# Thinning of cross-engine waits around the gate, normalisation and output-store stages, with a pre-credited semaphore for the output buffer

A Trainium2 kernel in raw Bass, reviewed for correctness before it was run.

## The reference

~~~python
import numpy as np
import jax
import jax.numpy as jnp
def _softmax(x, axis=-1):
    return jax.nn.softmax(x, axis=axis)
def _gelu(x):
    return jax.nn.gelu(x, approximate=True)
def _silu(x):
    return jax.nn.silu(x)
def _sigmoid(x):
    return jax.nn.sigmoid(x)
def _layernorm(x, axis=-1, eps=1e-05):
    m = jnp.mean(x, axis=axis, keepdims=True)
    v = jnp.var(x, axis=axis, keepdims=True)
    return (x - m) / jnp.sqrt(v + eps)
def _scatter_add(tgt, idx, src, axis=0):
    return tgt.at[idx].add(src)
def _segment_sum(src, seg, n):
    return jax.ops.segment_sum(src, seg, n)
kernel_name = 'mk_adj_resnorm_d1_adj_r2_cbbc6d'
def setup_inputs(seed: int=0):
    np.random.seed(seed)
    _w = jnp.asarray
    def _rec_inputs():
        import jax
        import jax.numpy as jnp
        _gk = jax.random.key(seed)
        x = 7.22e-05 + 1 * jax.random.normal(jax.random.fold_in(_gk, 1), (8, 1024, 128), jnp.float32)
        _a = jax.random.bernoulli(jax.random.fold_in(_gk, 2), 0.015625, (8, 1024, 1024))
        _a = jnp.logical_or(_a, jnp.swapaxes(_a, -1, -2))
        _a = jnp.logical_or(_a, jnp.eye(1024, dtype=bool))
        _af = _a.astype(jnp.float32)
        adj = _af
        return (x, adj)
    x, adj = _rec_inputs()
    def _L0_gnn_setup():
        import jax, jax.numpy as jnp
        import numpy as np
        from jax import lax
        DIM = 128
        EPS = 1e-05
        def _bn(h, g, b, m, v):
            scale = g / jnp.sqrt(v + EPS)
            return h * scale[None, :, None] + (b - m * scale)[None, :, None]
        def _conv1d(h, w, pad):
            return lax.conv_general_dilated(h, w, window_strides=(1,), padding=[(pad, pad)], dimension_numbers=('NCH', 'OIH', 'NCH'))
        key = jax.random.key(seed)
        ks = jax.random.split(key, 16)
        bs, n, d = (16, 1024, DIM)
        s = 0.05
        return {'x': jax.random.normal(ks[0], (bs, n, d), jnp.float32), 'mask': jnp.ones((bs, n, n), jnp.float32), 'w_se': jax.random.normal(ks[1], (3, d), jnp.float32) * s, 'b_se': jnp.zeros((3,), jnp.float32), 'conv1_w': jax.random.normal(ks[2], (d, d, 1), jnp.float32) * s, 'bn1_g': jnp.ones((d,), jnp.float32), 'bn1_b': jnp.zeros((d,), jnp.float32), 'bn1_m': jnp.zeros((d,), jnp.float32), 'bn1_v': jnp.ones((d,), jnp.float32), 'conv2_w': jax.random.normal(ks[3], (d, d, 17), jnp.float32) * s, 'bn2_g': jnp.ones((d,), jnp.float32), 'bn2_b': jnp.zeros((d,), jnp.float32), 'bn2_m': jnp.zeros((d,), jnp.float32), 'bn2_v': jnp.ones((d,), jnp.float32), 'w_msg': jax.random.normal(ks[4], (d, d), jnp.float32) * s, 'b_msg': jnp.zeros((d,), jnp.float32), 'w_ih': jax.random.normal(ks[5], (3 * d, 2 * d), jnp.float32) * s, 'b_ih': jnp.zeros((3 * d,), jnp.float32), 'w_hh': jax.random.normal(ks[6], (3 * d, d), jnp.float32) * s, 'b_hh': jnp.zeros((3 * d,), jnp.float32)}
    _L0_gnn_all = _L0_gnn_setup()
    _L0_gnn_in = {k: v for k, v in _L0_gnn_all.items() if k in ('w_se', 'b_se', 'conv1_w', 'bn1_g', 'bn1_b', 'bn1_m', 'bn1_v', 'conv2_w', 'bn2_g', 'bn2_b', 'bn2_m', 'bn2_v', 'w_msg', 'b_msg', 'w_ih', 'b_ih', 'w_hh', 'b_hh')}
    del _L0_gnn_all
    return {'x': x, 'adj': adj, 'L0_gnn_w_se': _L0_gnn_in['w_se'], 'L0_gnn_b_se': _L0_gnn_in['b_se'], 'L0_gnn_conv1_w': _L0_gnn_in['conv1_w'], 'L0_gnn_bn1_g': _L0_gnn_in['bn1_g'], 'L0_gnn_bn1_b': _L0_gnn_in['bn1_b'], 'L0_gnn_bn1_m': _L0_gnn_in['bn1_m'], 'L0_gnn_bn1_v': _L0_gnn_in['bn1_v'], 'L0_gnn_conv2_w': _L0_gnn_in['conv2_w'], 'L0_gnn_bn2_g': _L0_gnn_in['bn2_g'], 'L0_gnn_bn2_b': _L0_gnn_in['bn2_b'], 'L0_gnn_bn2_m': _L0_gnn_in['bn2_m'], 'L0_gnn_bn2_v': _L0_gnn_in['bn2_v'], 'L0_gnn_w_msg': _L0_gnn_in['w_msg'], 'L0_gnn_b_msg': _L0_gnn_in['b_msg'], 'L0_gnn_w_ih': _L0_gnn_in['w_ih'], 'L0_gnn_b_ih': _L0_gnn_in['b_ih'], 'L0_gnn_w_hh': _L0_gnn_in['w_hh'], 'L0_gnn_b_hh': _L0_gnn_in['b_hh']}
def reference(x, adj, L0_gnn_w_se, L0_gnn_b_se, L0_gnn_conv1_w, L0_gnn_bn1_g, L0_gnn_bn1_b, L0_gnn_bn1_m, L0_gnn_bn1_v, L0_gnn_conv2_w, L0_gnn_bn2_g, L0_gnn_bn2_b, L0_gnn_bn2_m, L0_gnn_bn2_v, L0_gnn_w_msg, L0_gnn_b_msg, L0_gnn_w_ih, L0_gnn_b_ih, L0_gnn_w_hh, L0_gnn_b_hh):
    import jax
    import jax.numpy as jnp
    def _L0_gnn_ref(x, mask, w_se, b_se, conv1_w, bn1_g, bn1_b, bn1_m, bn1_v, conv2_w, bn2_g, bn2_b, bn2_m, bn2_v, w_msg, b_msg, w_ih, b_ih, w_hh, b_hh):
        import jax, jax.numpy as jnp
        import numpy as np
        from jax import lax
        DIM = 128
        EPS = 1e-05
        def _bn(h, g, b, m, v):
            scale = g / jnp.sqrt(v + EPS)
            return h * scale[None, :, None] + (b - m * scale)[None, :, None]
        def _conv1d(h, w, pad):
            return lax.conv_general_dilated(h, w, window_strides=(1,), padding=[(pad, pad)], dimension_numbers=('NCH', 'OIH', 'NCH'))
        d = x.shape[-1]
        xc = jnp.transpose(x, (0, 2, 1))
        h = _bn(_conv1d(xc, conv1_w, 0), bn1_g, bn1_b, bn1_m, bn1_v)
        h = jax.nn.relu(h)
        h = _bn(_conv1d(h, conv2_w, 8), bn2_g, bn2_b, bn2_m, bn2_v)
        x_conv = jnp.transpose(jax.nn.relu(h + xc), (0, 2, 1))
        s = x @ w_se.T + b_se
        sq = jnp.sum(s * s, axis=-1)
        dist = sq[:, :, None] + sq[:, None, :] - 2.0 * jnp.einsum('bnd,bmd->bnm', s, s)
        A = jnp.exp(-dist) * mask
        msg = jax.nn.relu(x @ w_msg.T + b_msg)
        x_nmp = jnp.einsum('bnm,bmd->bnd', A, msg)
        x_in = jnp.concatenate([x_conv, x_nmp], axis=-1)
        gi = x_in @ w_ih.T + b_ih
        gh = x @ w_hh.T + b_hh
        gi_r, gi_z, gi_n = (gi[..., :d], gi[..., d:2 * d], gi[..., 2 * d:])
        gh_r, gh_z, gh_n = (gh[..., :d], gh[..., d:2 * d], gh[..., 2 * d:])
        r = jax.nn.sigmoid(gi_r + gh_r)
        z = jax.nn.sigmoid(gi_z + gh_z)
        nn_ = jnp.tanh(gi_n + r * gh_n)
        return (1.0 - z) * nn_ + z * x
    x = _layernorm(x + _L0_gnn_ref(x, adj, L0_gnn_w_se, L0_gnn_b_se, L0_gnn_conv1_w, L0_gnn_bn1_g, L0_gnn_bn1_b, L0_gnn_bn1_m, L0_gnn_bn1_v, L0_gnn_conv2_w, L0_gnn_bn2_g, L0_gnn_bn2_b, L0_gnn_bn2_m, L0_gnn_bn2_v, L0_gnn_w_msg, L0_gnn_b_msg, L0_gnn_w_ih, L0_gnn_b_ih, L0_gnn_w_hh, L0_gnn_b_hh), axis=-1)
    return x
_drawn_inputs = setup_inputs
def setup_inputs(seed=0):
    import zlib
    import numpy as np
    out = dict(_drawn_inputs(seed))
    spreads = {'L0_gnn_b_se': (0.0, 0.8),
     'L0_gnn_bn1_g': (1.0, 0.6),
     'L0_gnn_bn1_b': (0.0, 0.56),
     'L0_gnn_bn1_m': (0.0, 0.496),
     'L0_gnn_bn1_v': (1.0, 0.6),
     'L0_gnn_bn2_g': (1.0, 0.6),
     'L0_gnn_bn2_b': (0.0, 0.8),
     'L0_gnn_bn2_m': (0.0, 0.794),
     'L0_gnn_bn2_v': (1.0, 0.6),
     'L0_gnn_b_msg': (0.0, 0.1),
     'L0_gnn_b_ih': (0.0, 0.312),
     'L0_gnn_b_hh': (0.0, 0.424)}
    factors = {}
    for name, (base, spread) in spreads.items():
        noise = np.random.default_rng([zlib.crc32(name.encode()), seed]).standard_normal(out[name].shape)
        drawn = base * np.exp(spread * noise) if base else spread * noise
        out[name] = jnp.asarray(drawn.astype(out[name].dtype))
    for name, factor in factors.items():
        out[name] = (out[name] * factor).astype(out[name].dtype)
    return out
~~~

## The kernel before

This version passed the check below.

~~~python
from contextlib import ExitStack
import concourse.bass as bass
from concourse import mybir
F32 = mybir.dt.float32
F32R = mybir.dt.float32r
ALU = mybir.AluOpType
ACT = mybir.ActivationFunctionType
AX = mybir.AxisListType
P = 128
TAPS = 17
PAD = TAPS // 2
EPS = 1e-5
KROWS = 16
ROFF = 32
SOFF = 4
BANK = 512
W_C1 = 0
W_MSG = W_C1 + P
W_SE = W_MSG + P
W_HH = W_SE + SOFF
W_IHC = W_HH + 3 * P
W_IHN = W_IHC + 3 * P
W_C2 = W_IHN + 3 * P
W_ALL = W_C2 + TAPS * P
(G1, B1, M1, V1, G2, B2, M2, V2, BI_R, BI_Z, BI_N, BH_R, BH_Z, BH_N) = range(14)
(SC1, SH1, SC2, SH2, HB_R, HB_Z, HB_N) = range(7)
def build(nc, xT, adjT, w_c1, w_msg, w_se, w_hh, w_ih, w_c2, vec, b_msg, b_se, out):
    B, D, N = xT.shape
    NC = N // P
    HALVES = N // BANK
    PAIR = 2
    SLOTS = NC // PAIR
    CPB = 4
    with ExitStack() as ctx:
        def sb(name, shape, dt=F32):
            return ctx.enter_context(nc.sbuf_tensor(name, shape, dt))
        def pb(name, shape):
            return ctx.enter_context(nc.psum_tensor(name, shape, F32))
        def sem(name):
            return ctx.enter_context(nc.semaphore(name))
        w_hi = sb("w_hi", [P, W_ALL], F32R)
        w_lo = sb("w_lo", [P, W_ALL], F32R)
        vecs = sb("vecs", [P, 14])
        dv = sb("dv", [P, 7])
        bmsg = sb("bmsg", [P, NC, P])
        bse = sb("bse", [P, NC, SOFF])
        ident = sb("ident", [P, P])
        bn_var = sb("bn_var", [P, 2])
        neg_half = sb("neg_half", [P, NC])
        adj_ring = sb("adj_ring", [P, SLOTS, PAIR, N])
        x_f = [sb(f"x_f{p}", [P, N]) for p in range(2)]
        x_hi = [sb(f"x_hi{p}", [P, N], F32R) for p in range(2)]
        x_lo = [sb(f"x_lo{p}", [P, N], F32R) for p in range(2)]
        x_gate = sb("x_gate", [P, N])
        h_f = sb("h_f", [P, N])
        h_hi = [sb(f"h_hi{p}", [P, N + 2 * PAD], F32R) for p in range(2)]
        h_lo = [sb(f"h_lo{p}", [P, N + 2 * PAD], F32R) for p in range(2)]
        msg_f = sb("msg_f", [P, N])
        msg_hi = [sb(f"msg_hi{p}", [P, N], F32R) for p in range(2)]
        msg_lo = [sb(f"msg_lo{p}", [P, N], F32R) for p in range(2)]
        a_f = [sb(f"a_f{k}", [P, N]) for k in range(2)]
        a_hi = [sb(f"a_hi{p}", [P, N], F32R) for p in range(2)]
        a_lo = [sb(f"a_lo{p}", [P, N], F32R) for p in range(2)]
        c_tmp = sb("c_tmp", [P, BANK])
        c_f = sb("c_f", [P, BANK])
        c_hi = sb("c_hi", [P, N], F32R)
        c_lo = sb("c_lo", [P, N], F32R)
        n_hi = sb("n_hi", [P, N], F32R)
        n_lo = sb("n_lo", [P, N], F32R)
        score_l = sb("score_l", [KROWS, N], F32R)
        score_r = sb("score_r", [KROWS, N], F32R)
        s_f = sb("s_f", [P, NC, SOFF])
        s_sq = sb("s_sq", [P, NC, SOFF])
        s_norm = sb("s_norm", [P, NC, 1])
        s_aug = sb("s_aug", [P, NC, P])
        gates = sb("gates", [P, max(3 * N, W_ALL)])
        w_f = gates[:, 0:W_ALL]
        g_r = gates[:, 0:N]
        g_z = gates[:, N:2 * N]
        g_n = gates[:, 2 * N:3 * N]
        stats = sb("stats", [P, NC, 6])
        norm_d = sb("norm_d", [P, NC])
        norm_m = sb("norm_m", [P, NC])
        norm_q = sb("norm_q", [P, NC])
        rstd = sb("rstd", [P, NC])
        y_out = sb("y_out", [P, NC, P])
        ps_s = pb("ps_s", [P, N])
        ps_n = pb("ps_n", [P, N])
        ps_c = pb("ps_c", [P, N])
        ps_m = pb("ps_m", [P, N])
        w_first_in = sem("w_first_in"); w_rest_in = sem("w_rest_in"); v_in = sem("v_in"); x_in = sem("x_in"); xg_in = sem("xg_in")
        adj_in = [sem(f"adj_in{q}") for q in range(SLOTS)]
        out_done = sem("out_done")
        ident_zero = sem("ident_zero"); ident_set = sem("ident_set")
        w_hi_set = sem("w_hi_set"); w_lo_set = sem("w_lo_set"); se_zero = sem("se_zero")
        consts_set = sem("consts_set"); bn_eps = sem("bn_eps"); bn_rstd = sem("bn_rstd")
        dv_step = sem("dv_step"); dv_set = sem("dv_set"); pads_set = sem("pads_set")
        scores_ready = sem("scores_ready"); nmp_done = sem("nmp_done"); conv2_ready = sem("conv2_ready")
        r_ready = sem("r_ready"); z_ready = sem("z_ready"); hn_ready = sem("hn_ready")
        in_ready = sem("in_ready"); conv1_ready = sem("conv1_ready"); msg_ready = sem("msg_ready")
        s_ready = sem("s_ready"); aug_ready = sem("aug_ready"); yT_ready = sem("yT_ready")
        exp_done = sem("exp_done"); a_hi_set = sem("a_hi_set"); x_hi_set = sem("x_hi_set")
        h_f_set = sem("h_f_set"); h_hi_set = sem("h_hi_set"); msg_hi_set = sem("msg_hi_set")
        c_f_set = sem("c_f_set"); c_hi_set = sem("c_hi_set"); n_hi_set = sem("n_hi_set")
        l_set = sem("l_set"); r_act = sem("r_act"); z_act = sem("z_act"); hn_act = sem("hn_act")
        n_act = sem("n_act")
        masked = sem("masked"); a_lo_set = sem("a_lo_set"); x_lo_set = sem("x_lo_set")
        h_lo_set = sem("h_lo_set"); msg_f_set = sem("msg_f_set"); msg_lo_set = sem("msg_lo_set")
        c_tmp_set = sem("c_tmp_set"); c_lo_set = sem("c_lo_set"); n_lo_set = sem("n_lo_set")
        s_f_set = sem("s_f_set"); s_step = sem("s_step"); aug_set = sem("aug_set")
        r_set = sem("r_set"); rn_set = sem("rn_set"); pre_n_set = sem("pre_n_set")
        y_step = sem("y_step"); y_set = sem("y_set"); stats_set = sem("stats_set")
        norm_step = sem("norm_step"); var_set = sem("var_set"); out_set = sem("out_set")
        rstd_set = sem("rstd_set")
        block = ctx.enter_context(nc.Block())
        def runs(eng, batch):
            batch(0, 0, True, False)
            with eng.Fori(0, (B - 2) // 2) as i:
                batch(i * 2 + 1, 1, False, False)
                batch(i * 2 + 2, 0, False, False)
            batch(B - 1, (B - 1) % 2, False, True)
        @block.sync
        def _(sp):
            def load_x(b, p):
                sp.dma_start(x_f[p][:], xT[b]).then_inc(x_in, 16)
            def load_adj(b, q):
                src = adjT[b, q * PAIR * P:(q + 1) * PAIR * P, :].rearrange("(j p) n -> p j n", p=P)
                sp.dma_start(adj_ring[:, q], src).then_inc(adj_in[q], 16)
            load_x(0, 0)
            sp.dma_start(w_f[:, W_C1:W_C1 + P], w_c1).then_inc(w_first_in, 16)
            sp.dma_start(w_f[:, W_MSG:W_MSG + P], w_msg).then_inc(w_first_in, 16)
            sp.dma_start(w_f[:, W_SE:W_SE + 3], w_se).then_inc(w_first_in, 16)
            sp.dma_start(vecs[:], vec).then_inc(v_in, 16)
            for c in range(NC):
                sp.dma_start(bmsg[:, c, :], b_msg.partition_broadcast(P)).then_inc(v_in, 16)
                sp.dma_start(bse[:, c, 0:3], b_se.partition_broadcast(P)).then_inc(v_in, 16)
            sp.dma_start(w_f[:, W_C2:W_ALL], w_c2).then_inc(w_rest_in, 16)
            load_adj(0, 0)
            sp.dma_start(w_f[:, W_HH:W_HH + 3 * P], w_hh).then_inc(w_rest_in, 16)
            sp.dma_start(w_f[:, W_IHC:W_IHC + 3 * P], w_ih[0:P, :]).then_inc(w_rest_in, 16)
            sp.dma_start(w_f[:, W_IHN:W_IHN + 3 * P], w_ih[P:2 * P, :]).then_inc(w_rest_in, 16)
            for q in range(1, SLOTS):
                load_adj(0, q)
            def load_x_gate(g):
                sp.wait_ge(y_set, g)
                sp.dma_start(x_gate[:], xT[g]).then_inc(xg_in, 16)
            def store(g):
                sp.wait_ge(out_set, g + 1)
                sp.dma_start(out[g].rearrange("(c p) d -> p c d", p=P), y_out[:]).then_inc(out_done, 16)
            def batch(b, p, first, last):
                if not last:
                    if first:
                        sp.wait_ge(x_lo_set, 1)
                    else:
                        sp.wait_ge(c_tmp_set, b * HALVES)
                    load_x(b + 1, 1 - p)
                if not first:
                    load_x_gate(b - 1)
                if not last:
                    for q in range(SLOTS):
                        sp.wait_ge(masked, b * NC + PAIR * (q + 1))
                        load_adj(b + 1, q)
                if not first:
                    store(b - 1)
            runs(sp, batch)
            load_x_gate(B - 1)
            store(B - 1)
            sp.wait_ge(out_done, 16 * B)
        @block.tensor
        def _(pe):
            def three(outs, w0, w1, rhs_hi, rhs_lo, first, last):
                w_h, w_l = w_hi[:, w0:w1], w_lo[:, w0:w1]
                for lhs, rhs, k in ((w_h, rhs_hi, 0), (w_h, rhs_lo, 1), (w_l, rhs_hi, 2)):
                    for o, r in zip(outs, rhs):
                        mm = pe.matmul(o, lhs, r, start=(first and k == 0), stop=(last and k == 2))
                return mm
            def banks(t, off=0):
                return [t[:, off + h * BANK:off + (h + 1) * BANK] for h in range(HALVES)]
            def scores(b, c):
                if c == 0:
                    pe.wait_ge(l_set, b + 1)
                    pe.wait_ge(r_set, b + 1)
                else:
                    pe.wait_ge(masked, b * NC + c)
                for o, r in zip(banks(ps_s), banks(score_r)):
                    mm = pe.matmul(o, score_l[:, c * P:(c + 1) * P], r, start=True, stop=True)
                mm.then_inc(scores_ready, 1)
            def sum_messages(b, p, c, first):
                if c == 0:
                    pe.wait_ge(msg_lo_set, b + 1)
                    if not first:
                        pe.wait_ge(n_lo_set, b)
                pe.wait_ge(a_lo_set, b * NC + c + 1)
                m_h, m_l = (t[p][:, c * P:(c + 1) * P] for t in (msg_hi, msg_lo))
                a_h, a_l = banks(a_hi[c % 2]), banks(a_lo[c % 2])
                for lhs, rhs, k in ((m_h, a_h, 0), (m_h, a_l, 1), (m_l, a_h, 2)):
                    for o, r in zip(banks(ps_n), rhs):
                        mm = pe.matmul(o, lhs, r, start=(c == 0 and k == 0), stop=(c == NC - 1 and k == 2))
                mm.then_inc(nmp_done, 1)
            conv_passes = [(k, s) for k in range(TAPS) for s in range(3)]
            parts = NC // HALVES
            per_part = -(-len(conv_passes) // parts)
            def conv2(b, p, c, first):
                half, part = divmod(c, parts)
                if c == 0:
                    pe.wait_ge(h_lo_set, b + 1)
                if part == 0 and not first:
                    pe.wait_ge(c_tmp_set, (b - 1) * HALVES + half + 1)
                for n in range(part * per_part, min((part + 1) * per_part, len(conv_passes))):
                    k, s = conv_passes[n]
                    w = (w_lo if s == 2 else w_hi)[:, W_C2 + k * P:W_C2 + (k + 1) * P]
                    h = (h_lo if s == 1 else h_hi)[p][:, half * BANK + k:half * BANK + k + BANK]
                    mm = pe.matmul(ps_c[:, half * BANK:(half + 1) * BANK], w, h,
                                   start=(n == 0), stop=(n == len(conv_passes) - 1))
                if part == parts - 1:
                    mm.then_inc(conv2_ready, 1)
            def conv1(n, p):
                pe.wait_ge(x_lo_set, n + 1)
                three(banks(ps_m), W_C1, W_C1 + P, banks(x_hi[p]), banks(x_lo[p]),
                      True, True).then_inc(conv1_ready, 1)
            def by_node(n, p, ps, w0, width):
                for c in range(NC):
                    o = ps[:, c * width:(c + 1) * width]
                    for k, (x, w) in enumerate(((x_hi, w_hi), (x_hi, w_lo), (x_lo, w_hi))):
                        mm = pe.matmul(o, x[p][:, c * P:(c + 1) * P], w[:, w0:w0 + width],
                                       start=(k == 0), stop=(k == 2))
                return mm
            def score_operands(n):
                pe.wait_ge(aug_set, n + 1)
                for c in range(NC):
                    mm = pe.transpose(ps_s[:, c * P:(c + 1) * P], s_aug[:, c, :], ident[:])
                mm.then_inc(aug_ready, 1)
            def gate_hn(g, p, any_before):
                if any_before:
                    pe.wait_ge(out_set, g)
                three(banks(ps_m), W_HH + 2 * P, W_HH + 3 * P, banks(x_hi[p]), banks(x_lo[p]),
                      True, True).then_inc(hn_ready, 1)
            def gate_rz(g, p, j, ready):
                three(banks(ps_m), W_HH + j * P, W_HH + (j + 1) * P, banks(x_hi[p]), banks(x_lo[p]),
                      True, False)
                three(banks(ps_m), W_IHC + j * P, W_IHC + (j + 1) * P, banks(c_hi), banks(c_lo),
                      False, False)
                three(banks(ps_m), W_IHN + j * P, W_IHN + (j + 1) * P, banks(n_hi), banks(n_lo),
                      False, True).then_inc(ready, 1)
            def gate_r(g, p):
                pe.wait_ge(hn_act, g + 1)
                pe.wait_ge(c_lo_set, (g + 1) * HALVES)
                pe.wait_ge(n_lo_set, g + 1)
                gate_rz(g, p, 0, r_ready)
            def gate_z(g, p):
                pe.wait_ge(r_act, g + 1)
                gate_rz(g, p, 1, z_ready)
            def gate_in(g):
                pe.wait_ge(z_act, g + 1)
                three(banks(ps_m), W_IHC + 2 * P, W_IHC + 3 * P, banks(c_hi), banks(c_lo), True, False)
                three(banks(ps_m), W_IHN + 2 * P, W_IHN + 3 * P, banks(n_hi), banks(n_lo),
                      False, True).then_inc(in_ready, 1)
            def turn_y(g):
                pe.wait_ge(y_set, g + 1)
                for c in range(NC):
                    mm = pe.transpose(ps_m[:, c * P:(c + 1) * P], g_r[:, c * P:(c + 1) * P], ident[:])
                mm.then_inc(yT_ready, 1)
            def batch(b, p, first, last):
                for c in range(NC):
                    if c == NC - 1 and not last:
                        pe.wait_ge(s_f_set, b + 2)
                    scores(b, c)
                    if c == 0 and not first:
                        sum_messages(b - 1, 1 - p, NC - 1, False)
                    if not first:
                        if c == 1:
                            gate_hn(b - 1, 1 - p, True)
                        if c == 2:
                            gate_r(b - 1, 1 - p)
                        if c == 3:
                            gate_z(b - 1, 1 - p)
                        if c == 4:
                            gate_in(b - 1)
                    if c == 5 and not last:
                        if not first:
                            pe.wait_ge(pre_n_set, b)
                        conv1(b + 1, 1 - p)
                    if c == 6 and not last:
                        pe.wait_ge(h_hi_set, b + 2)
                        by_node(b + 1, 1 - p, ps_m, W_MSG, P).then_inc(msg_ready, 1)
                    if c == 7:
                        if not last:
                            pe.wait_ge(msg_f_set, b + 2)
                        if not first:
                            turn_y(b - 1)
                    conv2(b, p, c, first)
                    if c > 0:
                        sum_messages(b, p, c - 1, first)
                    if c == 6 and not last:
                        pe.wait_ge(masked, b * NC + c + 1)
                        by_node(b + 1, 1 - p, ps_s, W_SE, SOFF).then_inc(s_ready, 1)
                    if c == 7 and not last:
                        pe.wait_ge(masked, (b + 1) * NC)
                        score_operands(b + 1)
            pe.wait_ge(ident_set, 1)
            pe.wait_ge(w_lo_set, 1)
            conv1(0, 0)
            pe.wait_ge(h_hi_set, 1)
            by_node(0, 0, ps_m, W_MSG, P).then_inc(msg_ready, 1)
            by_node(0, 0, ps_s, W_SE, SOFF).then_inc(s_ready, 1)
            score_operands(0)
            pe.wait_ge(w_lo_set, 2)
            pe.wait_ge(pads_set, 4)
            pe.wait_ge(msg_f_set, 1)
            runs(pe, batch)
            p = (B - 1) % 2
            sum_messages(B - 1, p, NC - 1, False)
            gate_hn(B - 1, p, True)
            gate_r(B - 1, p)
            gate_z(B - 1, p)
            gate_in(B - 1)
            turn_y(B - 1)
        @block.scalar
        def _(act):
            def exps(b, c):
                act.wait_ge(scores_ready, b * NC + c + 1)
                act.activation(ps_s[:], ps_s[:], ACT.Exp, scale=-1.0).then_inc(exp_done, 1)
            def a_high(b, c, first):
                if not (first and c < 2):
                    act.wait_ge(nmp_done, b * NC + c - 1)
                act.wait_ge(masked, b * NC + c + 1)
                act.copy(a_hi[c % 2][:], a_f[c % 2][:]).then_inc(a_hi_set, 1)
            def x_high(n, p, reused):
                act.wait_ge(x_in, 16 * (n + 1))
                if reused:
                    act.wait_ge(z_ready, n - 1)
                act.copy(x_hi[p][:], x_f[p][:]).then_inc(x_hi_set, 1)
            def h_high(n, p, reused, prev):
                act.wait_ge(conv1_ready, n + 1)
                if prev:
                    act.wait_ge(h_lo_set, n)
                act.activation(h_f[:], ps_m[:], ACT.Relu, bias=dv[:, SH1:SH1 + 1],
                               scale=dv[:, SC1:SC1 + 1]).then_inc(h_f_set, 1)
                if reused:
                    act.wait_ge(conv2_ready, (n - 1) * HALVES)
                act.activation(h_hi[p][:, PAD:PAD + N], ps_m[:], ACT.Relu, bias=dv[:, SH1:SH1 + 1],
                               scale=dv[:, SC1:SC1 + 1]).then_inc(h_hi_set, 1)
            def msg_high(n, p, reused):
                act.wait_ge(msg_f_set, n + 1)
                if reused:
                    act.wait_ge(nmp_done, (n - 1) * NC)
                act.activation(msg_hi[p][:], msg_f[:], ACT.Relu).then_inc(msg_hi_set, 1)
            def left_operand(n):
                act.wait_ge(aug_ready, n + 1)
                act.copy(score_l[:], ps_s[0:KROWS, :]).then_inc(l_set, 1)
            def c_high(n, half, prev):
                act.wait_ge(c_tmp_set, n * HALVES + half + 1)
                if prev or half:
                    act.wait_ge(c_lo_set, n * HALVES + half)
                act.activation(c_f[:], c_tmp[:], ACT.Relu, bias=dv[:, SH2:SH2 + 1]).then_inc(c_f_set, 1)
                if prev:
                    act.wait_ge(in_ready, n)
                act.activation(c_hi[:, half * BANK:(half + 1) * BANK], c_tmp[:], ACT.Relu,
                               bias=dv[:, SH2:SH2 + 1]).then_inc(c_hi_set, 1)
            def n_high(n, prev):
                act.wait_ge(nmp_done, (n + 1) * NC)
                if prev:
                    act.wait_ge(in_ready, n)
                act.copy(n_hi[:], ps_n[:]).then_inc(n_hi_set, 1)
            def act_hn(g):
                act.wait_ge(hn_ready, g + 1)
                act.wait_ge(y_set, g)
                act.activation(g_n, ps_m[:], ACT.Identity, bias=dv[:, HB_N:HB_N + 1],
                               scale=0.5).then_inc(hn_act, 1)
            def act_r(g):
                act.wait_ge(r_ready, g + 1)
                act.wait_ge(yT_ready, g)
                act.activation(g_r, ps_m[:], ACT.Tanh, bias=dv[:, HB_R:HB_R + 1],
                               scale=0.5).then_inc(r_act, 1)
            def act_z(g):
                act.wait_ge(z_ready, g + 1)
                act.activation(g_z, ps_m[:], ACT.Tanh, bias=dv[:, HB_Z:HB_Z + 1],
                               scale=0.5).then_inc(z_act, 1)
            def act_n(g):
                act.wait_ge(pre_n_set, g + 1)
                act.activation(g_r, g_r, ACT.Tanh, bias=vecs[:, BI_N:BI_N + 1]).then_inc(n_act, 1)
            def batch(b, p, first, last):
                for c in range(NC):
                    exps(b, c)
                    a_high(b, c, first)
                    if not first:
                        if c == 0:
                            c_high(b - 1, 1, True)
                            n_high(b - 1, True)
                        if c == 1:
                            act_hn(b - 1)
                        if c == 2:
                            act_r(b - 1)
                        if c == 3:
                            act_z(b - 1)
                    if c == 4 and not last:
                        x_high(b + 1, 1 - p, not first)
                    if c == 4 and not first:
                        act_n(b - 1)
                    if c == 5 and not last:
                        h_high(b + 1, 1 - p, not first, True)
                    if c == 6:
                        if not last:
                            msg_high(b + 1, 1 - p, not first)
                        c_high(b, 0, not first)
                    if c == 7 and not last:
                        left_operand(b + 1)
            x_high(0, 0, False)
            act.wait_ge(dv_set, 1)
            h_high(0, 0, False, False)
            msg_high(0, 0, False)
            left_operand(0)
            runs(act, batch)
            c_high(B - 1, 1, True)
            n_high(B - 1, True)
            act_hn(B - 1)
            act_r(B - 1)
            act_z(B - 1)
            act_n(B - 1)
        @block.vector
        def _(dve):
            def mask(b, c, first):
                if not (first and c < 2):
                    dve.wait_ge(a_lo_set, b * NC + c - 1)
                dve.wait_ge(exp_done, b * NC + c + 1)
                if c % PAIR == 0:
                    dve.wait_ge(adj_in[c // PAIR], 16 * (b + 1))
                dve.tensor_tensor(a_f[c % 2][:], ps_s[:], adj_ring[:, c // PAIR, c % PAIR, :],
                                  ALU.mult).then_inc(masked, 1)
            def a_low(b, c):
                dve.wait_ge(a_hi_set, b * NC + c + 1)
                dve.tensor_tensor(a_lo[c % 2][:], a_f[c % 2][:], a_hi[c % 2][:].bitcast(F32),
                                  ALU.subtract).then_inc(a_lo_set, 1)
            def x_low(n, p):
                dve.wait_ge(x_hi_set, n + 1)
                dve.tensor_tensor(x_lo[p][:], x_f[p][:], x_hi[p][:].bitcast(F32),
                                  ALU.subtract).then_inc(x_lo_set, 1)
            def h_low(n, p):
                dve.wait_ge(h_hi_set, n + 1)
                dve.tensor_tensor(h_lo[p][:, PAD:PAD + N], h_f[:], h_hi[p][:, PAD:PAD + N].bitcast(F32),
                                  ALU.subtract).then_inc(h_lo_set, 1)
            def msg_full(n, prev):
                if prev:
                    dve.wait_ge(msg_lo_set, n)
                dve.wait_ge(msg_ready, n + 1)
                dve.tensor_tensor(msg_f[:], ps_m[:], bmsg[:].rearrange("p c d -> p (c d)"),
                                  ALU.add).then_inc(msg_f_set, 1)
            def msg_low(n, p):
                dve.wait_ge(msg_hi_set, n + 1)
                dve.scalar_tensor_tensor(out=msg_lo[p][:], in0=msg_f[:], scalar=0.0,
                                         in1=msg_hi[p][:].bitcast(F32), op0=ALU.max,
                                         op1=ALU.subtract).then_inc(msg_lo_set, 1)
            STEPS = 10
            def score_rows(n, prev):
                def rows(a, z, right=False):
                    o = ROFF if right else 0
                    return s_aug[:, :, o + a:o + z]
                def done(ins, k):
                    ins.then_inc(s_step, 1)
                    return n * STEPS + k
                if prev:
                    dve.wait_ge(aug_set, n)
                dve.wait_ge(s_ready, n + 1)
                dve.tensor_tensor(s_f[:], ps_s[:, 0:NC * SOFF].rearrange("p (c k) -> p c k", c=NC),
                                  bse[:], ALU.add).then_inc(s_f_set, 1)
                dve.wait_ge(s_f_set, n + 1)
                done(dve.tensor_tensor(s_sq[:], s_f[:], s_f[:], ALU.mult), 1)
                at_hi = done(dve.tensor_copy(rows(0, 3).bitcast(F32R), s_f[:, :, 0:3]), 2)
                dve.wait_ge(s_step, at_hi)
                at_norm = done(dve.tensor_reduce(s_norm[:], s_sq[:, :, 0:3], AX.X, ALU.add), 3)
                at_lo = done(dve.tensor_tensor(rows(3, 6).bitcast(F32R), s_f[:, :, 0:3], rows(0, 3),
                                               ALU.subtract), 4)
                dve.wait_ge(s_step, at_norm)
                at_qhi = done(dve.tensor_copy(rows(12, 13).bitcast(F32R), s_norm[:]), 5)
                dve.wait_ge(s_step, at_lo)
                done(dve.tensor_copy(rows(6, 12), rows(0, 6)), 6)
                dve.wait_ge(s_step, at_qhi)
                at_qlo = done(dve.tensor_tensor(rows(13, 14).bitcast(F32R), s_norm[:], rows(12, 13),
                                                ALU.subtract), 7)
                done(dve.tensor_scalar(rows(0, 6, True), rows(0, 6), -2.0, None, ALU.mult), 8)
                done(dve.tensor_scalar(rows(6, 9, True), rows(3, 6), -2.0, None, ALU.mult), 9)
                done(dve.tensor_scalar(rows(9, 12, True), rows(0, 3), -2.0, None, ALU.mult), 10)
                dve.wait_ge(s_step, at_qlo)
                dve.tensor_copy(rows(14, 16, True), rows(12, 14)).then_inc(aug_set, 1)
            def right_operand(n):
                dve.wait_ge(aug_ready, n + 1)
                dve.tensor_copy(score_r[:], ps_s[ROFF:ROFF + KROWS, :]).then_inc(r_set, 1)
            def c_temp(n, p, half):
                dve.wait_ge(conv2_ready, n * HALVES + half + 1)
                cols = slice(half * BANK, (half + 1) * BANK)
                dve.scalar_tensor_tensor(out=c_tmp[:], in0=ps_c[:, cols], scalar=dv[:, SC2:SC2 + 1],
                                         in1=x_f[p][:, cols], op0=ALU.mult,
                                         op1=ALU.add).then_inc(c_tmp_set, 1)
            def c_low(n, half):
                dve.wait_ge(c_hi_set, n * HALVES + half + 1)
                cols = slice(half * BANK, (half + 1) * BANK)
                dve.tensor_tensor(c_lo[:, cols], c_f[:], c_hi[:, cols].bitcast(F32),
                                  ALU.subtract).then_inc(c_lo_set, 1)
            def n_low(n):
                dve.wait_ge(n_hi_set, n + 1)
                dve.tensor_tensor(n_lo[:], ps_n[:], n_hi[:].bitcast(F32), ALU.subtract).then_inc(n_lo_set, 1)
            def reset_n(g):
                dve.wait_ge(r_act, g + 1)
                dve.scalar_tensor_tensor(out=g_n, in0=g_r, scalar=1.0, in1=g_n, op0=ALU.add,
                                         op1=ALU.mult).then_inc(rn_set, 1)
            def pre_n(g):
                dve.wait_ge(in_ready, g + 1)
                dve.wait_ge(rn_set, g + 1)
                dve.tensor_tensor(g_r, ps_m[:], g_n, ALU.add).then_inc(pre_n_set, 1)
            def blend(g):
                dve.wait_ge(n_act, g + 1)
                dve.wait_ge(xg_in, 16 * (g + 1))
                dve.tensor_tensor(g_n, x_gate[:], g_r, ALU.subtract).then_inc(y_step, 1)
                dve.wait_ge(y_step, 3 * g + 1)
                dve.scalar_tensor_tensor(out=g_z, in0=g_z, scalar=1.0, in1=g_n, op0=ALU.add,
                                         op1=ALU.mult).then_inc(y_step, 1)
                dve.wait_ge(y_step, 3 * g + 2)
                dve.scalar_tensor_tensor(out=g_r, in0=g_z, scalar=0.5, in1=g_r, op0=ALU.mult,
                                         op1=ALU.add).then_inc(y_step, 1)
            def add_x(g):
                dve.wait_ge(y_step, 3 * g + 3)
                dve.tensor_tensor(g_r, g_r, x_gate[:], ALU.add).then_inc(y_set, 1)
            NORM_STEPS = 6
            def norm_stats(g):
                dve.wait_ge(out_set, g)
                dve.wait_ge(yT_ready, g + 1)
                for c in range(NC):
                    ins = dve.bn_stats(stats[:, c, :], ps_m[:, c * P:(c + 1) * P])
                ins.then_inc(stats_set, 1)
                me, qe, mo, qo = (stats[:, :, k] for k in (1, 2, 4, 5))
                half = P // 2
                dve.wait_ge(stats_set, g + 1)
                dve.tensor_tensor(norm_d[:], me, mo, ALU.subtract).then_inc(norm_step, 1)
                dve.tensor_tensor(norm_m[:], me, mo, ALU.add).then_inc(norm_step, 1)
                dve.tensor_tensor(norm_q[:], qe, qo, ALU.add).then_inc(norm_step, 1)
                dve.wait_ge(norm_step, NORM_STEPS * g + 2)
                dve.tensor_tensor(norm_d[:], norm_d[:], norm_d[:], ALU.mult).then_inc(norm_step, 1)
                dve.tensor_scalar(norm_m[:], norm_m[:], 0.5, None, ALU.mult).then_inc(norm_step, 1)
                dve.wait_ge(norm_step, NORM_STEPS * g + 4)
                dve.scalar_tensor_tensor(out=norm_q[:], in0=norm_d[:], scalar=half / 2, in1=norm_q[:],
                                         op0=ALU.mult, op1=ALU.add).then_inc(norm_step, 1)
                dve.wait_ge(norm_step, NORM_STEPS * g + 6)
                dve.tensor_scalar(rstd[:], norm_q[:], 1.0 / P, EPS, ALU.mult, ALU.add).then_inc(var_set, 1)
            def norm_apply(g):
                dve.wait_ge(rstd_set, g + 1)
                dve.wait_ge(out_done, 16 * g)
                for c in range(NC):
                    ins = dve.tensor_scalar(y_out[:, c, :], ps_m[:, c * P:(c + 1) * P],
                                            norm_m[:, c:c + 1], rstd[:, c:c + 1], ALU.subtract, ALU.mult)
                ins.then_inc(out_set, 1)
            def batch(b, p, first, last):
                for c in range(NC):
                    mask(b, c, first)
                    if c == 0 and not first:
                        c_temp(b - 1, 1 - p, 1)
                    a_low(b, c)
                    if not first:
                        if c == 0:
                            c_low(b - 1, 1)
                            n_low(b - 1)
                        if c == 2:
                            reset_n(b - 1)
                    if c == 4 and not last:
                        x_low(b + 1, 1 - p)
                    if not first:
                        if c == 4:
                            pre_n(b - 1)
                        if c == 5:
                            blend(b - 1)
                            add_x(b - 1)
                    if c == 5 and not last:
                        h_low(b + 1, 1 - p)
                    if c == 6:
                        c_temp(b, p, 0)
                        if not last:
                            msg_full(b + 1, True)
                            msg_low(b + 1, 1 - p)
                        c_low(b, 0)
                        if not last:
                            score_rows(b + 1, True)
                    if c == 7:
                        if not first:
                            norm_stats(b - 1)
                        if not last:
                            right_operand(b + 1)
                        if not first:
                            norm_apply(b - 1)
            for p in range(2):
                for t in (h_hi, h_lo):
                    dve.memset(t[p][:, 0:PAD].bitcast(F32), 0.0)
                    dve.memset(t[p][:, PAD + N:].bitcast(F32), 0.0).then_inc(pads_set, 1)
            dve.memset(s_aug[:], 0.0).then_inc(se_zero, 1)
            dve.wait_ge(se_zero, 1)
            dve.memset(s_aug[:, :, 14:16], 1.0)
            dve.memset(s_aug[:, :, ROFF + 12:ROFF + 14], 1.0)
            dve.memset(bse[:, :, 3:4], 0.0)
            dve.memset(w_f[:, W_SE + 3:W_SE + 4], 0.0).then_inc(se_zero, 1)
            x_low(0, 0)
            def split_weights(w0, w1, k):
                dve.tensor_copy(w_hi[:, w0:w1], w_f[:, w0:w1]).then_inc(w_hi_set, 1)
                dve.wait_ge(w_hi_set, k)
                dve.tensor_tensor(w_lo[:, w0:w1], w_f[:, w0:w1], w_hi[:, w0:w1].bitcast(F32),
                                  ALU.subtract).then_inc(w_lo_set, 1)
            dve.wait_ge(se_zero, 2)
            dve.wait_ge(w_first_in, 16 * 3)
            split_weights(W_C1, W_SE + SOFF, 1)
            dve.wait_ge(v_in, 16 * (1 + 2 * NC))
            dve.tensor_scalar(bn_var[:], vecs[:, V1:V2 + 1:V2 - V1], EPS, None, ALU.add).then_inc(bn_eps, 1)
            dve.wait_ge(bn_rstd, 1)
            for k, (g, b, m, sc, sh) in enumerate(((G1, B1, M1, SC1, SH1), (G2, B2, M2, SC2, SH2))):
                dve.tensor_tensor(dv[:, sc:sc + 1], vecs[:, g:g + 1], bn_var[:, k:k + 1],
                                  ALU.mult).then_inc(dv_step, 1)
                dve.wait_ge(dv_step, 2 * k + 1)
                dve.tensor_tensor(bn_var[:, k:k + 1], vecs[:, m:m + 1], dv[:, sc:sc + 1],
                                  ALU.mult).then_inc(dv_step, 1)
                dve.wait_ge(dv_step, 2 * k + 2)
                dve.tensor_tensor(dv[:, sh:sh + 1], vecs[:, b:b + 1], bn_var[:, k:k + 1], ALU.subtract)
            dve.tensor_tensor(dv[:, HB_R:HB_Z + 1], vecs[:, BI_R:BI_Z + 1], vecs[:, BH_R:BH_Z + 1],
                              ALU.add).then_inc(dv_step, 1)
            dve.wait_ge(dv_step, 5)
            dve.tensor_scalar(dv[:, HB_R:HB_Z + 1], dv[:, HB_R:HB_Z + 1], 0.5, None, ALU.mult)
            dve.tensor_scalar(dv[:, HB_N:HB_N + 1], vecs[:, BH_N:BH_N + 1], 0.5, None,
                              ALU.mult).then_inc(dv_set, 1)
            h_low(0, 0)
            msg_full(0, False)
            msg_low(0, 0)
            score_rows(0, False)
            right_operand(0)
            dve.wait_ge(w_rest_in, 16 * 4)
            split_weights(W_HH, W_ALL, 2)
            runs(dve, batch)
            c_temp(B - 1, (B - 1) % 2, 1)
            c_low(B - 1, 1)
            n_low(B - 1)
            reset_n(B - 1)
            pre_n(B - 1)
            blend(B - 1)
            add_x(B - 1)
            norm_stats(B - 1)
            norm_apply(B - 1)
        @block.gpsimd
        def _(pool):
            pool.memset(neg_half[:], -0.5).then_inc(consts_set, 1)
            pool.memset(ident[:], 0.0).then_inc(ident_zero, 1)
            pool.wait_ge(ident_zero, 1)
            pool.affine_select(out=ident[:], in_=ident[:], compare_op=ALU.not_equal, fill=1.0, base=0,
                               pattern=[[-1, P]], channel_multiplier=1).then_inc(ident_set, 1)
            pool.wait_ge(consts_set, 1)
            pool.wait_ge(bn_eps, 1)
            pool.tensor_tensor(bn_var[:], bn_var[:], neg_half[:, 0:2], ALU.pow).then_inc(bn_rstd, 1)
            def norm_scale(g):
                pool.wait_ge(var_set, g + 1)
                pool.tensor_tensor(rstd[:], rstd[:], neg_half[:], ALU.pow).then_inc(rstd_set, 1)
            with pool.Fori(0, B) as g:
                norm_scale(g)
_ORDER = ["xT", "adjT", "w_c1", "w_msg", "w_se", "w_hh", "w_ih", "w_c2", "vec", "b_msg", "b_se"]
def kernel(**inputs):
    import numpy as np
    import concourse.bacc as bacc
    from concourse.bass_utils import run_bass_kernel_spmd
    a = {k.replace("L0_gnn_", ""): np.asarray(v) for k, v in inputs.items()}
    d = a["x"].shape[-1]
    arrays = {
        "xT": a["x"].transpose(0, 2, 1),
        "adjT": a["adj"].transpose(0, 2, 1),
        "w_c1": a["conv1_w"][:, :, 0].T,
        "w_msg": a["w_msg"].T,
        "w_se": a["w_se"].T,
        "w_hh": a["w_hh"].T,
        "w_ih": a["w_ih"].T,
        "w_c2": a["conv2_w"].transpose(1, 2, 0).reshape(d, -1),
        "vec": np.stack([a["bn1_g"], a["bn1_b"], a["bn1_m"], a["bn1_v"],
                         a["bn2_g"], a["bn2_b"], a["bn2_m"], a["bn2_v"],
                         *a["b_ih"].reshape(3, d), *a["b_hh"].reshape(3, d)], axis=1),
        "b_msg": a["b_msg"],
        "b_se": a["b_se"],
    }
    arrays = {k: np.ascontiguousarray(v) for k, v in arrays.items()}
    nc = bacc.Bacc("TRN2", target_bir_lowering=False, num_devices=1)
    args = [nc.dram_tensor(f"{n}_in", arrays[n].shape, F32, kind="ExternalInput").ap() for n in _ORDER]
    out = nc.dram_tensor("out", a["x"].shape, F32, kind="ExternalOutput").ap()
    build(nc, *args, out)
    r = run_bass_kernel_spmd(nc, [{f"{n}_in": arrays[n] for n in _ORDER}], core_ids=[0])
    return r.results[0]["out"]
~~~

## The change

The change drops waits that the author considers implied by other chains: the `x_gate` reload, the first gate matmul into `ps_m`, the ScalarE gate activations and the start of the normalisation. The output-store semaphore becomes `y_out_free`. It counts the buffer as free once at start-up through a DVE memset, and once more after each store, so `norm_apply(g)` waits for `16 * (g + 1)`. Arithmetic, layouts and issue order stay as they were.

~~~diff
--- before.py
+++ after.py
@@ -89,9 +89,9 @@
         ps_c = pb("ps_c", [P, N])
         ps_m = pb("ps_m", [P, N])
         w_first_in = sem("w_first_in"); w_rest_in = sem("w_rest_in"); v_in = sem("v_in"); x_in = sem("x_in"); xg_in = sem("xg_in")
         adj_in = [sem(f"adj_in{q}") for q in range(SLOTS)]
-        out_done = sem("out_done")
+        y_out_free = sem("y_out_free")
         ident_zero = sem("ident_zero"); ident_set = sem("ident_set")
         w_hi_set = sem("w_hi_set"); w_lo_set = sem("w_lo_set"); se_zero = sem("se_zero")
         consts_set = sem("consts_set"); bn_eps = sem("bn_eps"); bn_rstd = sem("bn_rstd")
         dv_step = sem("dv_step"); dv_set = sem("dv_set"); pads_set = sem("pads_set")
@@ -141,13 +141,12 @@
             sp.dma_start(w_f[:, W_IHN:W_IHN + 3 * P], w_ih[P:2 * P, :]).then_inc(w_rest_in, 16)
             for q in range(1, SLOTS):
                 load_adj(0, q)
             def load_x_gate(g):
-                sp.wait_ge(y_set, g)
                 sp.dma_start(x_gate[:], xT[g]).then_inc(xg_in, 16)
             def store(g):
                 sp.wait_ge(out_set, g + 1)
-                sp.dma_start(out[g].rearrange("(c p) d -> p c d", p=P), y_out[:]).then_inc(out_done, 16)
+                sp.dma_start(out[g].rearrange("(c p) d -> p c d", p=P), y_out[:]).then_inc(y_out_free, 16)
             def batch(b, p, first, last):
                 if not last:
                     if first:
                         sp.wait_ge(x_lo_set, 1)
@@ -164,9 +163,9 @@
                     store(b - 1)
             runs(sp, batch)
             load_x_gate(B - 1)
             store(B - 1)
-            sp.wait_ge(out_done, 16 * B)
+            sp.wait_ge(y_out_free, 16 * (B + 1))
         @block.tensor
         def _(pe):
             def three(outs, w0, w1, rhs_hi, rhs_lo, first, last):
                 w_h, w_l = w_hi[:, w0:w1], w_lo[:, w0:w1]
@@ -229,11 +228,9 @@
                 pe.wait_ge(aug_set, n + 1)
                 for c in range(NC):
                     mm = pe.transpose(ps_s[:, c * P:(c + 1) * P], s_aug[:, c, :], ident[:])
                 mm.then_inc(aug_ready, 1)
-            def gate_hn(g, p, any_before):
-                if any_before:
-                    pe.wait_ge(out_set, g)
+            def gate_hn(g, p):
                 three(banks(ps_m), W_HH + 2 * P, W_HH + 3 * P, banks(x_hi[p]), banks(x_lo[p]),
                       True, True).then_inc(hn_ready, 1)
             def gate_rz(g, p, j, ready):
                 three(banks(ps_m), W_HH + j * P, W_HH + (j + 1) * P, banks(x_hi[p]), banks(x_lo[p]),
@@ -268,9 +265,9 @@
                     if c == 0 and not first:
                         sum_messages(b - 1, 1 - p, NC - 1, False)
                     if not first:
                         if c == 1:
-                            gate_hn(b - 1, 1 - p, True)
+                            gate_hn(b - 1, 1 - p)
                         if c == 2:
                             gate_r(b - 1, 1 - p)
                         if c == 3:
                             gate_z(b - 1, 1 - p)
@@ -309,9 +306,9 @@
             pe.wait_ge(msg_f_set, 1)
             runs(pe, batch)
             p = (B - 1) % 2
             sum_messages(B - 1, p, NC - 1, False)
-            gate_hn(B - 1, p, True)
+            gate_hn(B - 1, p)
             gate_r(B - 1, p)
             gate_z(B - 1, p)
             gate_in(B - 1)
             turn_y(B - 1)
@@ -363,14 +360,12 @@
                     act.wait_ge(in_ready, n)
                 act.copy(n_hi[:], ps_n[:]).then_inc(n_hi_set, 1)
             def act_hn(g):
                 act.wait_ge(hn_ready, g + 1)
-                act.wait_ge(y_set, g)
                 act.activation(g_n, ps_m[:], ACT.Identity, bias=dv[:, HB_N:HB_N + 1],
                                scale=0.5).then_inc(hn_act, 1)
             def act_r(g):
                 act.wait_ge(r_ready, g + 1)
-                act.wait_ge(yT_ready, g)
                 act.activation(g_r, ps_m[:], ACT.Tanh, bias=dv[:, HB_R:HB_R + 1],
                                scale=0.5).then_inc(r_act, 1)
             def act_z(g):
                 act.wait_ge(z_ready, g + 1)
@@ -521,9 +516,8 @@
                 dve.wait_ge(y_step, 3 * g + 3)
                 dve.tensor_tensor(g_r, g_r, x_gate[:], ALU.add).then_inc(y_set, 1)
             NORM_STEPS = 6
             def norm_stats(g):
-                dve.wait_ge(out_set, g)
                 dve.wait_ge(yT_ready, g + 1)
                 for c in range(NC):
                     ins = dve.bn_stats(stats[:, c, :], ps_m[:, c * P:(c + 1) * P])
                 ins.then_inc(stats_set, 1)
@@ -542,9 +536,9 @@
                 dve.wait_ge(norm_step, NORM_STEPS * g + 6)
                 dve.tensor_scalar(rstd[:], norm_q[:], 1.0 / P, EPS, ALU.mult, ALU.add).then_inc(var_set, 1)
             def norm_apply(g):
                 dve.wait_ge(rstd_set, g + 1)
-                dve.wait_ge(out_done, 16 * g)
+                dve.wait_ge(y_out_free, 16 * (g + 1))
                 for c in range(NC):
                     ins = dve.tensor_scalar(y_out[:, c, :], ps_m[:, c * P:(c + 1) * P],
                                             norm_m[:, c:c + 1], rstd[:, c:c + 1], ALU.subtract, ALU.mult)
                 ins.then_inc(out_set, 1)
@@ -594,8 +588,9 @@
             dve.memset(s_aug[:, :, 14:16], 1.0)
             dve.memset(s_aug[:, :, ROFF + 12:ROFF + 14], 1.0)
             dve.memset(bse[:, :, 3:4], 0.0)
             dve.memset(w_f[:, W_SE + 3:W_SE + 4], 0.0).then_inc(se_zero, 1)
+            dve.memset(y_out[:, 0, :], 0.0).then_inc(y_out_free, 16)
             x_low(0, 0)
             def split_weights(w0, w1, k):
                 dve.tensor_copy(w_hi[:, w0:w1], w_f[:, w0:w1]).then_inc(w_hi_set, 1)
                 dve.wait_ge(w_hi_set, k)
~~~

## The check

The check is the build for the chip, then a run in the instruction-level simulator with its race detector on. The run must end, and the outputs must be finite and agree with the reference within bounds. The ways it can end:

A. it passes
B. a data race: two accesses to the same memory (SBUF, PSUM or DRAM) that nothing orders, a PSUM bank conflict among them
C. a semaphore race: a wait that different increments can meet, or an increment or clear that is not ordered with a wait and can change what the wait sees
D. deadlock or hang: instructions wait on each other for ever, whether the build finds the cycle, the simulator stops, or the run times out
E. NaN or inf turns up in an output or on the way
F. wrong values: finite, but they differ from the reference by more than the check allows
G. a read of memory that was never written or still holds another tile's data, or an access out of bounds
H. the build refuses the kernel: no space, an operand or instruction that the hardware rules do not allow, or a check of the builder such as low-precision accumulation
I. the chip stops the program with an error

## The review, before the run

Only ordering changes, so each removed wait needs a replacement chain in the first batch, the `Fori` body, the last batch and the tail. Here B = 8, NC = 8 and HALVES = 2.

**`x_gate`, without `sp.wait_ge(y_set, g)`.** `load_x_gate(g)` overwrites what `blend(g-1)` and `add_x(g-1)` read. SP has already run `store(g-1)`, which waits for `out_set >= g`. That increment comes from `norm_apply(g-1)`, which follows `yT_ready`, which follows `y_set`. The tail call also comes after `store(B-2)`. Safe.

**`g_n`, without `act.wait_ge(y_set, g)`.** `act_hn(g)` waits for `hn_ready`. PE reaches that `gate_hn` only after `turn_y(g-1)`, which itself waits for `y_set >= g`. Safe, tail included.

**`g_r`, without `act.wait_ge(yT_ready, g)`.** `act_r(g)` waits for `r_ready`. The PE matmuls behind it follow the transposes of `turn_y(g-1)` in PE order. Safe.

**`stats`, `norm_d`, `norm_m`, `rstd`, without `dve.wait_ge(out_set, g)`.** `norm_apply(g-1)` precedes `add_x(g)` on DVE. `y_set` goes to PE, and `yT_ready >= g + 1` returns before the first `bn_stats`. Safe.

**`y_out_free`.** The memset gives 16 and `norm_apply(0)` needs 16. Store 0 is issued only after `out_set >= 1`, so it cannot supply that first count. `norm_apply(g)` needs the memset plus g stores, and only one store is ever in flight. The final wait is 16 * 9 = 144 = 16 + 8 * 16. The memset of `y_out[:, 0, :]` is ordered before `norm_apply(0)` by the same wait. The counts are sound. What is unusual is a compute instruction adding 16 to a semaphore that DMAs also increment. The Trainium skill's DMA page advises a dedicated semaphore that is zero at first DMA use, so some risk of refusal remains.

**`ps_m`, without `pe.wait_ge(out_set, g)` in `gate_hn`.** This place deserves the least trust. `gate_hn(g)` overwrites both banks of `ps_m`, while `norm_stats(g-1)` and `norm_apply(g-1)` read the transposed y from those banks.

Inside the pipeline, `gate_hn(b-1)` runs at c == 1 of batch b, after `scores(b, 1)`. That call waits for `masked >= b*NC + 1`, raised by `mask(b, 0)`. On DVE, `mask(b, 0)` follows `norm_apply(b-2)`, the end of batch b-1. The removed wait was redundant there, for b = 1 to 7.

The tail differs. `gate_hn(7)` is called after `runs`, with no later batch's mask ahead of it. PE's last waits before it are:
- `turn_y(6)`: `y_set >= 7`, satisfied at c == 5 of DVE's last batch.
- `sum_messages(7, p, 6, ...)`: `a_lo_set >= 63`.
- `sum_messages(7, p, 7, False)`: `a_lo_set >= 64`, raised by `a_low(7, 7)`.

DVE's c == 7 step in the last batch runs `mask(7, 7)`, `a_low(7, 7)`, then `norm_stats(6)` and `norm_apply(6)`. The increment PE waits for therefore comes before both readers of `ps_m`. The deleted `out_set >= 7` was the only edge from `norm_apply(6)` to this write.

Between `turn_y(6)` and `gate_hn(7)` PE has 12 conv2 matmuls and two groups of 6 message matmuls. DVE has eight `bn_stats`, a chain of small steps, a GpSimd `pow` and eight `tensor_scalar` reads. That spacing is timing, not order. The PE write and the DVE reads share banks and partitions, which the Trainium skill's PSUM page lists as a collision when simultaneous. If the write lands early, batch 6 is also normalised from gate data.

**Other checks.** Nothing waits on a count that is never produced, so no deadlock. Shapes, dtypes and numerics are untouched. The partial memset of `y_out` is enough, since `norm_apply` writes all of it before any store.

A 4%, B 81%, C 5%, D 1%, E 0%, F 2%, G 1%, H 5%, I 1%.

Forecast: B

## The result

The version failed with a data race.

~~~text
PsumBankConflict: PSUM bank conflict (core 0): PE WRITE(ps_m) and the earlier DVE READ(ps_m) both use PSUM bank 6, partitions 0-31, and nothing orders them: the earlier instruction is DVE instruction #513 and engine PE is only synchronized with DVE instructions through #509. Two engines may not access one 2048-byte PSUM bank within the same 32-partition quadrant at the same time, reads included and whether or not their bytes overlap (here partitions 0-127 on DVE and 0-127 on PE): the bank is one single-ported RAM per partition and the hardware does not arbitrate. On trn2 the NEFF runs to completion and NRT reports TRAINIUM_NC_ERROR_TYPE_PSUM_COLLISION (NRT_EXEC_COMPLETED_WITH_ERR, code 1004), a colliding read can return corrupted data and a colliding Activation or DVE write is mostly dropped; measured for every pairing of a PE write, an Activation read or write and a DVE read or write in one block, clean across quadrants and across banks. Order the two with a semaphore wait, or put them on different banks. (neuron-cc's scheduler fences such pairs, in a pass concourse does not run; Tile serializes the accesses to each PSUM bank.)
Prior Instruction I-2561 : DVE BNStats out=[dt.float32@stats_set+18:[[48, 128], [1, 6]]] in=[dt.float32@ps_m_set+384:[[1024, 128], [1, 128]]] 
Current Instruction I-1516 :  PE Matmult out=[dt.float32@ps_m_set:[[1024, 128], [1, 512]]] in=[dt.float32r@x_hi1_set:[[1024, 128], [1, 512]], dt.float32r@w_hi_set+516:[[3588, 128], [1, 128]]] start_tensor_calc=True stop_tensor_calc=False tile_size=(128, 128) tile_position=(0, 0) 
~~~

## The repair

A later version passed the same check. Against the failing version:

~~~diff
--- before.py
+++ after.py
@@ -307,6 +307,7 @@
             runs(pe, batch)
             p = (B - 1) % 2
             sum_messages(B - 1, p, NC - 1, False)
+            pe.wait_ge(out_set, B - 1)
             gate_hn(B - 1, p)
             gate_r(B - 1, p)
             gate_z(B - 1, p)
~~~

## Why

The fault is the deletion of these two lines from `gate_hn`, for its call after `runs(pe, batch)`:

`if any_before:`
`pe.wait_ge(out_set, g)`

With B = 8 that call is `gate_hn(7, 1)`. Its matmuls overwrite both banks of `ps_m`, from which DVE may still be normalising batch 6.

The message identifies both sides:
- **The writer.** It reads `x_hi1` and `w_hi` at offset 516. W_HH is 128 + 128 + 4 = 260, so W_HH + 2P is 516, the first column of the `gate_hn` weights. It has start set and stop clear, and 512 output columns from offset 0, so it is the first pass on the first half of `ps_m`. The `Fori` body's second batch also uses `x_hi1` in `gate_hn`. The repair touches only the tail call and the check then passes, so the tail is the trip.
- **The reader.** The BNStats reads `ps_m` at 384 and writes `stats` at 18, which is c = 3 in `norm_stats`. By the review's order this is `norm_stats(6)`.
- **The bank.** `ps_s`, `ps_n`, `ps_c` and `ps_m` take two banks each, so bank 6 is the first half of `ps_m` if they are laid out in declaration order.

In the last batch at c == 7, DVE runs `mask(7, 7)`, `a_low(7, 7)`, `norm_stats(6)` and `norm_apply(6)`, in that order. PE passes `turn_y(6)`, `conv2`, and the last two `sum_messages` calls. Those two wait for `a_lo_set` at 63 and 64, and the 64th increment comes from `a_low(7, 7)`. After that PE issues `gate_hn(7)` with no further wait.

If c = 3 is #513, then c = 0 is #510. "Through #509" therefore ends just before the first `bn_stats`. If waits carry no number, #509 is `a_low(7, 7)` itself. That numbering is inferred, but the boundary falls there either way.

Inside the pipeline the same call is covered. `scores(b, 1)` waits for `masked` at b*NC + 1. That increment comes from `mask(b, 0)`, which DVE issues after `norm_apply(b-2)`. No batch 8 exists to supply such a `mask` for the tail.

The repair is one line, `pe.wait_ge(out_set, B - 1)`, placed before the tail's `gate_hn`. `out_set` rises once per batch, on the last `tensor_scalar` of `norm_apply`. A count of 7 means `norm_apply(6)` has finished, and the `bn_stats` reads precede it on DVE. It is the wait the deleted line made at g = 7, so it cures the fault and does not merely silence the check. It adds no cycle: `norm_apply(6)` needs `y_out_free` at 112, which is the memset plus stores 0 to 5, and none of those depends on `gate_hn(7)`.

Everything else in the change stays in the version that passed: the deleted `y_set`, `yT_ready` and DVE `out_set` waits, and the `y_out_free` credit of 16 from a memset. None of it has to do with the fault.

The run does not settle whether PE's write would have reached `ps_m` before the `norm_apply(6)` reads and spoiled batch 6. The message names a `bn_stats` read only, and no output values are shown.

## On a chip

The missing order exists on a chip too. The Trainium skill's PSUM page measures a TensorE write beside a VectorE read of one bank and quadrant as a `PSUM_COLLISION` (status 1004) with mostly wrong data in the reader, and even without a collision an early write would replace the y values that `norm_apply(6)` still has to read. Whether the two would overlap in time in this kernel is not shown; nothing but timing keeps them apart.

## The review in hindsight

The review was right in letter, place and mechanism. The deciding step was to treat the tail as a separate case after showing that the removed wait was redundant in the pipeline: "`gate_hn(7)` is called after `runs`, with no later batch's mask ahead of it."

It then listed PE's last waits with their counts, 63 and 64, and placed the 64th increment, from `a_low(7, 7)`, ahead of `norm_stats(6)` in DVE order. The tool's boundary at #509, with the c = 0 read at #510 by counting back from #513, agrees with that.

It also refused to take the 12 conv2 matmuls and the message matmuls as an order: "That spacing is timing, not order." The remaining doubt, that a memset adding 16 to a semaphore shared with DMAs might be refused, is settled for the build and the simulator by the repaired version, which keeps it and passes; no run on a chip is shown. No real flaw shows.

## What to carry to other kernels

When a wait is removed as redundant, name the increment that replaces it, and check that this increment exists in every place the helper is called: first batch, loop body, last batch and the drain after the loop. In a software pipeline the covering increment often comes from the next batch's work, which the drain does not have. Look at the waits the writing engine passes before the write and check that one of them needs, directly or through other engines' waits, an increment raised by the last read of the buffer, or by a compute instruction or an explicit drain after it in the reader's program order (a nop or a DMA does not serve by itself); an increment raised just before the read does not order that read.
